# A change to a kernel

A Trainium2 kernel in Tile for eight cores. Each change is traced through the code before it is run; then its result is given, and at the end why.

## The reference

~~~python
import numpy as np
import jax
import jax.numpy as jnp
def _softmax(x, axis=-1):
    return jax.nn.softmax(x, axis=axis)
def _gelu(x):
    return jax.nn.gelu(x, approximate=True)
def _silu(x):
    return jax.nn.silu(x)
def _sigmoid(x):
    return jax.nn.sigmoid(x)
def _layernorm(x, axis=-1, eps=1e-05):
    m = jnp.mean(x, axis=axis, keepdims=True)
    v = jnp.var(x, axis=axis, keepdims=True)
    return (x - m) / jnp.sqrt(v + eps)
def _scatter_add(tgt, idx, src, axis=0):
    return tgt.at[idx].add(src)
def _segment_sum(src, seg, n):
    return jax.ops.segment_sum(src, seg, n)
kernel_name = 'mk_flamingo_gated_d1_seqx_r8_808dc8'
def setup_float32(seed: int=0):
    np.random.seed(seed)
    _w = jnp.asarray
    def _rec_inputs():
        import jax
        import jax.numpy as jnp
        _rk = jax.random.key(0)
        x = 7.22e-05 + 1 * jax.random.normal(jax.random.fold_in(_rk, 1), (2, 512, 128), jnp.float32)
        _lenS = 512 - jax.random.randint(jax.random.fold_in(_rk, 7), (2,), 0, max(1, 512 // 4) + 1, jnp.int32)
        _lenS2 = 32 - jax.random.randint(jax.random.fold_in(_rk, 8), (2,), 0, max(1, 32 // 4) + 1, jnp.int32)
        _ctx_1024P = jax.random.normal(jax.random.fold_in(_rk, 11), (2, 16, 128), jnp.float32)
        _ctx_1024c = jax.random.dirichlet(jax.random.fold_in(_rk, 511), 0.3 * jnp.ones((16,), jnp.float32), (2, 32))
        _ctx_1024t = jnp.einsum('bsk,bkd->bsd', _ctx_1024c, _ctx_1024P)
        _ctx_1024t = _ctx_1024t * jax.lax.rsqrt(jnp.mean(jnp.square(_ctx_1024t)) + 1e-12) * 0.953939
        ctx_1024 = 4.13588e-05 + 0.999923 * (_ctx_1024t + 0.3 * jax.random.normal(jax.random.fold_in(_rk, 611), (2, 32, 128), jnp.float32))
        _g = jax.random.normal(jax.random.fold_in(_rk, 9001), (2, 1), jnp.float32)
        _g = jnp.sign(_g) * jnp.maximum(jnp.abs(_g), 1.0) + (_g == 0) * 1.0
        g_xattn = _g[0]
        g_ffn = _g[1]
        return (x, ctx_1024, g_xattn, g_ffn)
    x, ctx_1024, g_xattn, g_ffn = _rec_inputs()
    def _L0_xattn_setup():
        import jax, jax.numpy as jnp
        import numpy as np
        EMBED = 128
        HEADS = 16
        HEAD_DIM = EMBED // HEADS
        key = jax.random.key(0)
        ks = jax.random.split(key, 10)
        B, N, M = (4, 256, 256)
        s = 1.0 / np.sqrt(EMBED)
        return {'xq': jax.random.normal(ks[0], (B, N, EMBED), jnp.float32), 'xk': jax.random.normal(ks[1], (B, M, EMBED), jnp.float32), 'xv': jax.random.normal(ks[2], (B, M, EMBED), jnp.float32), 'Wq': jax.random.normal(ks[3], (EMBED, EMBED), jnp.float32) * s, 'bq': jnp.zeros((EMBED,), jnp.float32), 'Wk': jax.random.normal(ks[4], (EMBED, EMBED), jnp.float32) * s, 'bk': jnp.zeros((EMBED,), jnp.float32), 'Wv': jax.random.normal(ks[5], (EMBED, EMBED), jnp.float32) * s, 'bv': jnp.zeros((EMBED,), jnp.float32), 'Wo': jax.random.normal(ks[6], (EMBED, EMBED), jnp.float32) * s}
    _L0_xattn_all = _L0_xattn_setup()
    _L0_xattn_in = {k: v for k, v in _L0_xattn_all.items() if k in ('Wq', 'bq', 'Wk', 'bk', 'Wv', 'bv', 'Wo')}
    del _L0_xattn_all
    def _L0_ffn_setup():
        import jax, jax.numpy as jnp
        import numpy as np
        HIDDEN = 128
        INTER = 512
        N_EXPERTS = 8
        TOP_K = 2
        INIT_STD = 0.02
        key = jax.random.key(0)
        ks = jax.random.split(key, 6)
        x = jax.random.normal(ks[0], (2, 128, HIDDEN), dtype=jnp.float32)
        Wg = jax.random.normal(ks[1], (N_EXPERTS, HIDDEN), dtype=jnp.float32) * INIT_STD
        W1 = jax.random.normal(ks[2], (N_EXPERTS, HIDDEN, INTER), dtype=jnp.float32) * INIT_STD
        b1 = jnp.zeros((N_EXPERTS, INTER), dtype=jnp.float32)
        W2 = jax.random.normal(ks[3], (N_EXPERTS, INTER, HIDDEN), dtype=jnp.float32) * INIT_STD
        b2 = jnp.zeros((N_EXPERTS, HIDDEN), dtype=jnp.float32)
        return {'x': x, 'Wg': Wg, 'W1': W1, 'b1': b1, 'W2': W2, 'b2': b2}
    _L0_ffn_all = _L0_ffn_setup()
    _L0_ffn_in = {k: v for k, v in _L0_ffn_all.items() if k in ('Wg', 'W1', 'b1', 'W2', 'b2')}
    del _L0_ffn_all
    return {'x': x, 'ctx_1024': ctx_1024, 'g_xattn': g_xattn, 'g_ffn': g_ffn, 'L0_xattn_Wq': _L0_xattn_in['Wq'], 'L0_xattn_bq': _L0_xattn_in['bq'], 'L0_xattn_Wk': _L0_xattn_in['Wk'], 'L0_xattn_bk': _L0_xattn_in['bk'], 'L0_xattn_Wv': _L0_xattn_in['Wv'], 'L0_xattn_bv': _L0_xattn_in['bv'], 'L0_xattn_Wo': _L0_xattn_in['Wo'], 'L0_ffn_Wg': _L0_ffn_in['Wg'], 'L0_ffn_W1': _L0_ffn_in['W1'], 'L0_ffn_b1': _L0_ffn_in['b1'], 'L0_ffn_W2': _L0_ffn_in['W2'], 'L0_ffn_b2': _L0_ffn_in['b2']}
def reference_float32(x, ctx_1024, g_xattn, g_ffn, L0_xattn_Wq, L0_xattn_bq, L0_xattn_Wk, L0_xattn_bk, L0_xattn_Wv, L0_xattn_bv, L0_xattn_Wo, L0_ffn_Wg, L0_ffn_W1, L0_ffn_b1, L0_ffn_W2, L0_ffn_b2):
    import jax
    import jax.numpy as jnp
    def _L0_xattn_ref(xq, xk, xv, Wq, bq, Wk, bk, Wv, bv, Wo):
        import jax, jax.numpy as jnp
        import numpy as np
        EMBED = 128
        HEADS = 16
        HEAD_DIM = EMBED // HEADS
        B, N, _ = xq.shape
        M = xk.shape[1]
        scale = HEAD_DIM ** (-0.5)
        q = (xq @ Wq.T + bq).reshape(B, N, HEADS, HEAD_DIM).transpose(0, 2, 1, 3)
        k = (xk @ Wk.T + bk).reshape(B, M, HEADS, HEAD_DIM).transpose(0, 2, 1, 3)
        v = (xv @ Wv.T + bv).reshape(B, M, HEADS, HEAD_DIM).transpose(0, 2, 1, 3)
        scores = jnp.einsum('bhnd,bhmd->bhnm', q, k) * scale
        weights = jax.nn.softmax(scores, axis=-1)
        out = jnp.einsum('bhnm,bhmd->bhnd', weights, v)
        out = out.transpose(0, 2, 1, 3).reshape(B, N, EMBED)
        return out @ Wo.T
    def _L0_ffn_ref(x, Wg, W1, b1, W2, b2):
        import jax, jax.numpy as jnp
        import numpy as np
        HIDDEN = 128
        INTER = 512
        N_EXPERTS = 8
        TOP_K = 2
        INIT_STD = 0.02
        orig_shape = x.shape
        xt = x.reshape(-1, HIDDEN)
        T = xt.shape[0]
        logits = xt @ Wg.T
        topk_logits, topk_idx = jax.lax.top_k(logits, TOP_K)
        w = jax.nn.softmax(topk_logits, axis=-1)
        rows = jnp.arange(T)[:, None]
        gates = jnp.zeros((T, N_EXPERTS), xt.dtype).at[rows, topk_idx].add(w)
        h = jnp.einsum('th,ehi->tei', xt, W1) + b1
        h = jax.nn.gelu(h, approximate=False)
        o = jnp.einsum('tei,eih->teh', h, W2) + b2
        y = jnp.einsum('te,teh->th', gates, o)
        return y.reshape(orig_shape)
    x = x + jnp.tanh(g_xattn[0]) * _L0_xattn_ref(_layernorm(x, axis=-1), ctx_1024, ctx_1024, L0_xattn_Wq, L0_xattn_bq, L0_xattn_Wk, L0_xattn_bk, L0_xattn_Wv, L0_xattn_bv, L0_xattn_Wo)
    x = x + jnp.tanh(g_ffn[0]) * _L0_ffn_ref(_layernorm(x, axis=-1), L0_ffn_Wg, L0_ffn_W1, L0_ffn_b1, L0_ffn_W2, L0_ffn_b2)
    return x
_drawn_inputs = setup_float32
def setup_float32(seed=0):
    import zlib
    import numpy as np
    out = dict(_drawn_inputs(seed))
    spreads = {'L0_xattn_bq': (0.0, 0.347),
     'L0_xattn_bk': (0.0, 0.8),
     'L0_xattn_bv': (0.0, 0.1),
     'L0_ffn_b1': (0.0, 0.562),
     'L0_ffn_b2': (0.0, 0.1)}
    factors = {}
    for name, (base, spread) in spreads.items():
        noise = np.random.default_rng([zlib.crc32(name.encode()), seed]).standard_normal(out[name].shape)
        drawn = base * np.exp(spread * noise) if base else spread * noise
        out[name] = jnp.asarray(drawn.astype(out[name].dtype))
    for name, factor in factors.items():
        out[name] = (out[name] * factor).astype(out[name].dtype)
    return out
def setup_inputs():
    return {k: jnp.asarray(v).astype(jnp.bfloat16) for k, v in setup_float32(0).items()}
def reference(**inputs):
    out = reference_float32(**{k: v.astype(jnp.float32) for k, v in inputs.items()})
    return jax.tree.map(lambda v: v.astype(jnp.bfloat16), out)
~~~

## The kernel

This version passes the check below.

~~~python
import numpy as np
import ml_dtypes
from concourse import mybir
import concourse.bass as bass
BF = mybir.dt.bfloat16
F32 = mybir.dt.float32
U32 = mybir.dt.uint32
ACT = mybir.ActivationFunctionType
ALU = mybir.AluOpType
AX = mybir.AxisListType
ENG = mybir.EngineType
def input_shard_spec():
    return {
        "x": (("core_a",), ("core_b", "hbm"), None),
        "ctx_1024": (("core_a",), None, None),
    }
def kernel(tc, ins, outs):
    with tc.sbuf_pool(name="sb", bufs=1) as sb, tc.psum_pool(name="ps", bufs=1) as ps:
        body(tc, ins, outs, sb, ps)
def body(tc, ins, outs, sb, ps):
    nc = tc.nc
    out = outs[0]
    x, ctx = ins["x"], ins["ctx_1024"]
    Wq, Wk, Wv, Wo = (ins["L0_xattn_" + n] for n in ("Wq", "Wk", "Wv", "Wo"))
    bq, bk, bv = (ins["L0_xattn_" + n] for n in ("bq", "bk", "bv"))
    Wg, W1, b1, W2, b2 = (ins["L0_ffn_" + n] for n in ("Wg", "W1", "b1", "W2", "b2"))
    V, A, P, T, SY = nc.vector, nc.scalar, nc.gpsimd, nc.tensor, nc.sync
    every = [sb.tile([128, 512], BF, name="every%d" % h) for h in range(2)]
    with tc.manual_schedule(engines={ENG.PE, ENG.Activation, ENG.DVE, ENG.Pool, ENG.SP}):
        def S(shape, dt, name):
            return sb.tile(shape, dt, name=name)
        allb = ps.tile([128, 8, 512], F32, name="allb")
        def bank(n, dt, name):
            return allb[:, n] if dt == F32 else allb[:, n].bitcast(dt)
        def mm(o, l, r, start, stop):
            return T.matmul(o, l, r, start=start, stop=stop, skip_group_check=True)
        x_sb = S([128, 128], BF, "x_sb")
        ctx_sb = S([128, 128], BF, "ctx_sb")
        wk_sb, wq_sb, wv_sb, wo_sb = (S([128, 128], BF, n) for n in ("wk_sb", "wq_sb", "wv_sb", "wo_sb"))
        bkc, bvc = (S([128, 1], BF, n) for n in ("bkc", "bvc"))
        bqr = S([128, 128], BF, "bqr")
        gc = S([128, 2], BF, "gc")
        b17 = S([128, 4], BF, "b17")
        BR = S([128, 512], BF, "BR")
        wg_sb = S([128, 128], BF, "wg_sb")
        b2s = S([128, 128], BF, "b2s")
        w1_sb = S([128, 8, 512], BF, "w1_sb")
        w2_sb = S([128, 8, 4, 128], BF, "w2_sb")
        dummy = S([128, 512], BF, "dummy")
        ident = S([128, 128], BF, "ident")
        perm = S([128, 2, 16, 4], BF, "perm")
        mask16 = S([128, 16], BF, "mask16")
        em = S([128, 4, 16], BF, "em")
        eps, one, mhalf = (S([128, 1], F32, n) for n in ("eps", "one", "mhalf"))
        A.preload_act_table_set("natural_log_exp_and_others")
        V.memset(dummy[:], 0.0)
        V.memset(ident[:], 0.0)
        V.memset(perm[:], 0.0)
        V.memset(mask16[:], 1.0)
        V.memset(em[:], 1.0)
        V.memset(eps[:], 1e-5)
        V.memset(one[:], 1.0)
        V.memset(mhalf[:], -0.5)
        V.memset(ctx_sb[32:64, :], 0.0)
        V.memset(ctx_sb[64:128, :], 0.0)
        V.memset(bqr[:], 0.0)
        V.memset(BR[:], 0.0)
        V.memset(wg_sb[:], 0.0)
        V.memset(b2s[:], 0.0)
        SY.dma_start(out=x_sb[:], in_=x[0])
        SY.dma_start(out=wk_sb[:], in_=Wk[:, :])
        SY.dma_start(out=ctx_sb[0:32, :], in_=ctx[0])
        SY.dma_start(out=wq_sb[:], in_=Wq[:, :])
        SY.dma_start(out=bkc[:], in_=bk[:].unsqueeze(1))
        SY.dma_start(out=bqr[0:1, :], in_=bq[:].unsqueeze(0))
        SY.dma_start(out=wv_sb[:], in_=Wv[:, :])
        SY.dma_start(out=gc[:, 0:1], in_=ins["g_xattn"][:].unsqueeze(0).to_broadcast([128, 1]))
        SY.dma_start(out=wo_sb[:], in_=Wo[:, :])
        SY.dma_start(out=wg_sb[0:8, :], in_=Wg[:, :])
        SY.dma_start(out=BR[0:8, :], in_=b1[:, :])
        SY.dma_start(out=gc[:, 1:2], in_=ins["g_ffn"][:].unsqueeze(0).to_broadcast([128, 1]))
        SY.dma_start(out=bvc[:], in_=bv[:].unsqueeze(1))
        def load_w1(e, n=2):
            SY.dma_start(out=w1_sb[:, e:e + n, :], in_=W1[e:e + n].rearrange("e h i -> h e i"))
        def load_w2(e):
            SY.dma_start(out=w2_sb[:, e:e + 2], in_=W2[e:e + 2].rearrange("e (p c) h -> p e c h", c=4))
        load_w1(0)
        SY.dma_start(out=b2s[0:8, :], in_=b2[:, :])
        load_w1(2, 4)
        SY.dma_start(out=b17[:], in_=b1[7].rearrange("(p c) -> p c", c=4))
        load_w2(0)
        load_w1(6)
        load_w2(2)
        load_w2(4)
        load_w2(6)
        P.affine_select(out=ident[:], in_=ident[:], compare_op=ALU.not_equal, fill=1.0, base=0,
                        pattern=[[-1, 128]], channel_multiplier=1)
        P.affine_select(out=perm[:], in_=perm[:], compare_op=ALU.not_equal, fill=1.0, base=0,
                        pattern=[[-4, 2], [-8, 16], [-1, 4]], channel_multiplier=1)
        permf = perm[:].rearrange("p h a b -> p (h a b)")
        P.affine_select(out=mask16[:], in_=mask16[:], compare_op=ALU.is_ge, fill=0.0, base=0,
                        pattern=[[-8, 16]], channel_multiplier=1)
        P.affine_select(out=mask16[:], in_=mask16[:], compare_op=ALU.is_ge, fill=0.0, base=7,
                        pattern=[[8, 16]], channel_multiplier=-1)
        kmask = S([128, 16, 32], BF, "kmask")
        P.tensor_copy(kmask[:], mask16[:].unsqueeze(2).to_broadcast([128, 16, 32]))
        P.affine_select(out=em[:], in_=em[:], compare_op=ALU.is_ge, fill=0.0, base=0,
                        pattern=[[128, 4], [-32, 16]], channel_multiplier=1)
        P.affine_select(out=em[:], in_=em[:], compare_op=ALU.is_ge, fill=0.0, base=31,
                        pattern=[[-128, 4], [32, 16]], channel_multiplier=-1)
        ef = S([128, 4, 16, 8], BF, "ef")
        for j in range(4):
            P.tensor_copy(ef[:, j], em[:, j].unsqueeze(2).to_broadcast([128, 16, 8]))
        iota = S([128, 8], U32, "iota")
        P.iota(iota[:], pattern=[[1, 8]], base=0, channel_multiplier=0, allow_small_or_imprecise_dtypes=True)
        tgx, tgf = S([128, 1], F32, "tgx"), S([128, 1], F32, "tgf")
        P.tensor_scalar(tgx[:], gc[:, 0:1], 30.0, None, op0=ALU.min)
        cent = S([128, 128], BF, "cent")
        V.tensor_scalar(cent[:], ident[:], -1.0 / 128, None, op0=ALU.add)
        wb = bank(7, F32, "wb")
        def warm(k, n=512):
            for _ in range(k):
                mm(wb[:, 0:n], dummy[:, 0:128], dummy[:, 0:n], True, True)
        def sel(r, n):
            return ident[:, r:r + 1].to_broadcast([128, n])
        b1v = BR[:].rearrange("e (p c) -> e p c", c=4)
        hbank = (0, 2, 4, 6, 3, 7, 5, 2)
        obank = (1, 0) * 4
        hp = {e: allb[:, b] for e, b in enumerate(hbank)}
        started = {7}
        def prefill(e, cs=(0, 1, 2, 3)):
            for c in cs:
                mm(hp[e][:, 128 * c:128 * c + 128], b1v[:, :, c], sel(e, 128), e not in started, False)
                started.add(e)
        warm(4)
        warm(2, 128)
        st1 = S([128, 6], F32, "st1")
        V.bn_stats(st1[:], x_sb[:])
        mv1 = S([128, 2], F32, "mv1")
        V.bn_aggr(mv1[:], st1[:])
        ln1 = S([128, 1], F32, "ln1")
        r1 = S([128, 1], BF, "r1")
        xc = S([128, 128], BF, "xc")
        V.tensor_scalar(xc[:], x_sb[:], mv1[:, 0:1], None, op0=ALU.subtract)
        t0 = bank(0, BF, "t0")
        T.transpose(t0[:, 0:128], wk_sb[:], ident[:])
        warm(1, 128)
        t1 = bank(3, BF, "t1")
        T.transpose(t1[:, 0:128], ctx_sb[:], ident[:])
        wkT = S([128, 128], BF, "wkT")
        A.activation(ln1[:], mv1[:, 1:2], ACT.Ln, bias=eps[:])
        A.copy(wkT[:], t0[:, 0:128])
        sd1 = S([128, 1], BF, "sd1")
        A.activation(sd1[:], ln1[:], ACT.Exp, scale=0.5)
        A.activation(r1[:], ln1[:], ACT.Exp, scale=-0.5)
        t3 = bank(1, F32, "t3")
        mm(t3[:, 0:128], xc[:], permf, True, True)
        warm(2, 128)
        t2 = bank(2, BF, "t2")
        T.transpose(t2[:, 0:128], wq_sb[:], ident[:])
        ctxT = S([128, 4, 32], BF, "ctxT")
        V.tensor_copy(ctxT[:], t1[:, 0:32].unsqueeze(1).to_broadcast([128, 4, 32]))
        wqT = S([128, 128], BF, "wqT")
        V.tensor_copy(wqT[:], t2[:, 0:128])
        xcT = S([128, 128], BF, "xcT")
        A.copy(xcT[:], t3[:, 0:128])
        kt = bank(0, F32, "kt")
        mm(kt[:, 0:32], wkT[:], ctxT[:, 0], True, True)
        rb = bank(4, F32, "rb")
        sdp = bank(5, F32, "sdp")[:, 0:128]
        mm(sdp, sd1[:].to_broadcast([128, 128]), permf, True, True)
        mm(rb[:, 0:128], r1[:].to_broadcast([128, 128]), permf, True, True)
        sdr = S([128, 128], BF, "sdr")
        V.tensor_copy(sdr[:], sdp)
        warm(2, 128)
        ktb = S([128, 32], BF, "ktb")
        A.activation(ktb[:], kt[:, 0:32], ACT.Identity, bias=bkc[:])
        rbs = S([128, 128], F32, "rbs")
        A.copy(rbs[:], rb[:, 0:128])
        q0 = bank(1, F32, "q0")
        mm(q0[:, 0:128], wqT[:], xcT[:], True, False)
        mm(q0[:, 0:128], bqr[:], sdr[:], False, True)
        warm(1, 128)
        KB = S([128, 16, 32], BF, "KB")
        KBf = KB[:].rearrange("p h m -> p (h m)")
        def mask_k(i):
            V.tensor_tensor(KB[:, 8 * i:8 * i + 8], ktb[:].unsqueeze(1).to_broadcast([128, 8, 32]),
                            kmask[:, 8 * i:8 * i + 8], op=ALU.mult)
        mask_k(0)
        seen = S([128, 1], F32, "seen")
        V.tensor_copy(seen[:], rbs[:, 0:1])
        qT = S([128, 128], BF, "qT")
        V.tensor_tensor(qT[:], q0[:, 0:128], rbs[:], op=ALU.mult)
        mask_k(1)
        nm = S([128, 16], BF, "nm")
        pT = S([128, 512], BF, "pT")
        v4 = bank(6, F32, "v4")
        v4b = S([128, 128], BF, "v4b")
        t5 = bank(5, BF, "t5")
        T.transpose(t5[:, 0:128], wv_sb[:], ident[:])
        xtp = v4[:, 384:512]
        mm(xtp, x_sb[:], permf, True, False)
        wvT = S([128, 128], BF, "wvT")
        A.copy(wvT[:], t5[:, 0:128])
        A.activation(tgx[:], tgx[:], ACT.Exp, scale=2.0)
        s0, s1 = bank(2, F32, "s0"), bank(1, F32, "s1")
        mm(s0[:, 0:128], qT[:], KBf[:, 0:128], True, True)
        mm(s1[:, 0:128], qT[:], KBf[:, 128:256], True, True)
        mm(s1[:, 128:384], qT[:], KBf[:, 256:512], False, True)
        for g, sg in enumerate((s0[:, 0:128], s1[:, 0:128], s1[:, 128:256], s1[:, 256:384])):
            V.tensor_reduce(nm[:, 4 * g:4 * g + 4], sg.rearrange("p (h m) -> p h m", h=4), AX.X, ALU.max, negate=True)
        sT = [bank(b, F32, "sT")[:, 0:128] for b in (0, 4, 5, 7)]
        for g in range(3):
            mm(sT[g], KBf[:, 128 * g:128 * g + 128], qT[:], True, False)
        mm(v4[:, 0:128], ctxT[:].rearrange("p j m -> p (j m)"), wvT[:], False, True)
        mm(sT[3], KBf[:, 384:512], qT[:], True, False)
        A.activation(tgx[:], tgx[:], ACT.Ln, bias=one[:])
        A.activation(tgx[:], tgx[:], ACT.Exp, scale=-1.0)
        P.tensor_scalar(tgx[:], tgx[:], -2.0, 1.0, op0=ALU.mult, op1=ALU.add)
        P.tensor_scalar(tgf[:], gc[:, 1:2], 30.0, None, op0=ALU.min)
        A.copy(v4b[:], v4[:, 0:128])
        xw = bank(3, F32, "xw")
        wgp, wop = xw[:, 0:64].bitcast(BF), xw[:, 128:384]
        mm(wop[:, 0:128], wo_sb[:], cent[:], True, False)
        mm(wop[:, 128:256], wo_sb[:], ident[:], False, False)
        VB = S([128, 4, 128], BF, "VB")
        V.tensor_tensor(VB[:], v4b[:].unsqueeze(1).to_broadcast([128, 4, 128]),
                        ef[:].rearrange("p j h d -> p j (h d)"), op=ALU.mult)
        xT = S([128, 128], BF, "xT")
        V.tensor_copy(xT[:], xtp)
        for g in range(4):
            for h in range(4):
                T.matmul(sT[g][32 * h:32 * h + 32, :], nm[:, 4 * g + h:4 * g + h + 1].to_broadcast([128, 32]), ident[:],
                         start=False, stop=True, tile_position=(0, 32 * h), skip_group_check=True)
            A.activation(pT[:, 128 * g:128 * g + 128], sT[g], ACT.Exp, scale=8 ** -0.5)
        T.transpose(wgp, wg_sb[:], ident[:])
        wgT = S([128, 8], BF, "wgT")
        V.tensor_copy(wgT[:], wgp[:, 0:8])
        x2c, x2r = bank(7, F32, "x2c"), bank(1, F32, "x2r")
        V.memset(x2c[:, 128:129], (128 * 1e-5) ** 0.5)
        A.activation(tgf[:], tgf[:], ACT.Exp, scale=2.0)
        smp, otp = bank(2, F32, "smp"), bank(4, F32, "otp")
        cw, b1c = S([128, 8], BF, "cw"), S([128, 8], F32, "b1c")
        def sums(j):
            mm(smp[:, 0:128], ef[:, j].rearrange("p h d -> p (h d)"), pT[:, 128 * j:128 * j + 128], j == 0, j == 3)
        def heads(j):
            mm(otp[:, 0:128], VB[:, j], pT[:, 128 * j:128 * j + 128], j == 0, j == 3)
        sums(0)
        prefill(0)
        sums(1)
        sums(2)
        sums(3)
        A.activation(smp[:, 0:128], smp[:, 0:128], ACT.Ln)
        mm(v4[:, 256:264], cent[:], wgT[:], False, True)
        mm(v4[:, 272:280], b1v[:, :, 0], ident[:, 0:8], False, True)
        for j in range(4):
            heads(j)
        woT = S([128, 264], BF, "woT")
        V.tensor_scalar(woT[:, 0:256], wop[:, 0:256], tgx[:], None, op0=ALU.mult)
        V.tensor_copy(cw[:], v4[:, 256:264])
        rsm = S([128, 128], F32, "rsm")
        A.activation(rsm[:], smp[:, 0:128], ACT.Exp, scale=-1.0)
        A.activation(tgf[:], tgf[:], ACT.Ln, bias=one[:])
        A.activation(tgf[:], tgf[:], ACT.Exp, scale=-1.0)
        P.tensor_scalar(tgf[:], tgf[:], -2.0, 1.0, op0=ALU.mult, op1=ALU.add)
        hg = S([128, 1], F32, "hg")
        P.tensor_scalar(hg[:], tgf[:], 0.5, None, op0=ALU.mult)
        bvb = bvc[:].to_broadcast([128, 128])
        x2t = allb[:, 3, 0:128]
        mm(x2c[:, 0:128], xT[:], cent[:], True, False)
        mm(x2r[:, 0:128], xT[:], ident[:], True, False)
        mm(x2t, cent[:], xT[:], True, False)
        mm(v4[:, 264:272], wo_sb[:], cw[:], False, True)
        mm(x2r[:, 128:136], xT[:], cw[:], False, False)
        prefill(6, (1, 2, 3))
        mm(x2c[:, 0:128], bvb, woT[:, 0:128], False, False)
        mm(x2t, woT[:, 0:128], bvb, False, False)
        prefill(1)
        oT = S([128, 128], BF, "oT")
        V.tensor_tensor(oT[:], otp[:, 0:128], rsm[:], op=ALU.mult)
        V.tensor_scalar(woT[:, 256:264], v4[:, 264:272], tgx[:], None, op0=ALU.mult)
        V.tensor_copy(b1c[:], v4[:, 272:280])
        mm(x2c[:, 0:128], oT[:], woT[:, 0:128], False, True)
        mm(x2t, woT[:, 0:128], oT[:], False, True)
        mm(x2r[:, 0:136], bvb, woT[:, 128:264], False, False)
        mm(x2r[:, 0:136], oT[:], woT[:, 128:264], False, False)
        prefill(2)
        sq = S([128, 129], F32, "sq")
        ss = S([128, 1], F32, "ss")
        A.activation(sq[:], x2c[:, 0:129], ACT.Square, scale=128 ** -0.5, accum_out=ss[:])
        A.preload_act_table_set("gelu_and_others")
        lg = S([128, 8], F32, "lg")
        x2ts = S([128, 128], F32, "x2ts")
        V.tensor_copy(x2ts[:], x2t)
        V.tensor_copy(lg[:], x2r[:, 128:136])
        top = S([128, 8], F32, "top")
        V.max(top[:], lg[:])
        x2s = S([128, 128], F32, "x2s")
        V.tensor_copy(x2s[:], x2r[:, 0:128])
        r2 = S([128, 1], BF, "r2")
        P.tensor_tensor(r2[:], ss[:], mhalf[:], op=ALU.pow)
        prefill(3)
        prefill(4)
        rb2 = hp[6][:, 0:128]
        mm(rb2, r2[:].to_broadcast([128, 128]), ident[:], False, True)
        prefill(5)
        ob = [allb[:, obank[e], 128 * (e // 2):][:, 0:128] for e in range(8)]
        def bias2(e):
            mm(ob[e], sel(e, 128), b2s[:], e < 2, False)
        for e in range(0, 8, 2):
            bias2(e)
        idx = S([128, 8], U32, "idx")
        V.max_index(idx[:], top[:], lg[:])
        dl, dr = S([128, 1], F32, "dl"), S([128, 1], F32, "dr")
        V.tensor_scalar(dl[:], top[:, 0:1], top[:, 1:2], -0.5, op0=ALU.subtract, op1=ALU.mult)
        m12 = S([128, 2, 8], F32, "m12")
        V.tensor_tensor(m12[:], iota[:].unsqueeze(1).to_broadcast([128, 2, 8]),
                        idx[:, 0:2].unsqueeze(2).to_broadcast([128, 2, 8]), op=ALU.is_equal)
        xmT = S([128, 128], BF, "xmT")
        V.tensor_tensor(dr[:], dl[:], r2[:], op=ALU.mult)
        V.tensor_tensor(xmT[:], rb2, x2ts[:], op=ALU.mult)
        mh = S([128, 2, 8], F32, "mh")
        V.tensor_scalar(mh[:], m12[:], hg[:], None, op0=ALU.mult)
        md, ms, G = (S([128, 8], F32, n) for n in ("md", "ms", "G"))
        V.tensor_tensor(md[:], mh[:, 1], mh[:, 0], op=ALU.subtract)
        V.tensor_tensor(ms[:], mh[:, 1], mh[:, 0], op=ALU.add)
        V.tensor_copy(rb2, b1c[:, 6:7].to_broadcast([128, 128]))
        th = S([128, 1], F32, "th")
        hT = {e: S([128, 512], BF, "hT%d" % e) for e in range(8)}
        def up(e, cs=(0, 1, 2, 3)):
            w1v = w1_sb[:, e, :].rearrange("k (p c) -> k p c", c=4)
            for c in cs:
                mm(hp[e][:, 128 * c:128 * c + 128], w1v[:, :, c], xmT[:], False, c == 3)
            if 3 in cs:
                A.activation(hT[e][:], hp[e][:], ACT.Gelu)
        acc = [x2s]
        mine = S([128, 128], BF, "mine")
        def down(e):
            for c in range(4):
                mm(ob[e], hT[e][:, 128 * c:128 * c + 128], w2_sb[:, e, c], False, c == 3)
            na = mine if e == 7 else S([128, 128], F32, "acc%d" % e)
            V.scalar_tensor_tensor(na[:], ob[e], G[:, e:e + 1], acc[0][:], op0=ALU.mult, op1=ALU.add)
            acc[0] = na
        A.activation(th[:], dr[:], ACT.Tanh)
        up(0)
        V.scalar_tensor_tensor(G[:], md[:], th[:], ms[:], op0=ALU.mult, op1=ALU.add)
        up(1)
        def bias1(cs):
            n = len(cs)
            V.tensor_copy(hp[7][:, 128 * cs[0]:128 * (cs[0] + n)].rearrange("p (c t) -> p c t", c=n),
                          b17[:, cs[0]:cs[0] + n].unsqueeze(2).to_broadcast([128, n, 128]))
        up(2)
        up(3)
        up(4, (0,))
        down(0)
        for e in range(1, 8, 2):
            bias2(e)
        bias1((0, 1))
        down(1)
        bias1((2,))
        up(4, (1, 2, 3))
        down(2)
        bias1((3,))
        up(5)
        down(3)
        up(6)
        down(4)
        up(7)
        down(5)
        down(6)
        down(7)
    with tc.collective(replica_groups=[list(range(8))], shared_outs=[e[:] for e in every], sems=2) as cc:
        for h in range(2):
            n = cc.remote_dma_broadcast_einops(every[h][:], mine[64 * h:64 * h + 64, :], remote_sem=cc.sems[h],
                                               repeat="R (a b) f -> S (R a) (b f)", sizes={"b": 4})
        for h in range(2):
            cc.wait_inc(cc.sems[h], n, acquire=[every[h][:]])
    of = out[:, :, :].flatten().rearrange("(p h f) -> h p f", p=128, h=2)
    nc.sync.dma_start(out=of[0], in_=every[0][:])
    nc.sync.dma_start(out=of[1], in_=every[1][:])
~~~

## The check

Each version is built for the chip and then run in the instruction-level simulator with its race detector on. The run must end, and the outputs must be finite and agree with the reference within bounds. A version can fail by a data race, a semaphore race, a deadlock, NaN or inf, wrong values, a read of memory that it has not written, or a refusal by the build. The simulator fills memory that was never written with NaN and refuses most reads of bytes that still belong to an earlier tile. Tile gives a tile its slot at its first write; tiles of one tag take their slots in the order in which the code first writes them, while other ready work may be reordered; a deadlock over slots is found when the kernel is built. The race detector takes semaphore waits and drains, with what follows from them, as order. Queue order serves between TensorE's matmuls and transposes, except in the row-tile case below; on another engine it does not order a compute instruction's write after an earlier compute instruction's read, whatever the distance. It also counts as data races, when nothing orders them, two engines on one PSUM bank and 32-partition quadrant, reads included; two matmuls from different row tiles of one tiling mode into one bank and quadrant; and two Pool instructions in which different Q7 cores both read or both write the same 16 partitions, the cores being counted from each operand's start partition. A wait on an engine's compute instruction covers its earlier compute instructions. Most reads of SBUF or PSUM bytes last written under another tensor's name are refused, padding included.

## Change 1, to the kernel above

~~~diff
--- before.py
+++ after.py
@@ -289,12 +289,11 @@
         ss = S([128, 1], F32, "ss")
         A.activation(sq[:], x2c[:, 0:129], ACT.Square, scale=128 ** -0.5, accum_out=ss[:])
         A.preload_act_table_set("gelu_and_others")
-        lg = S([128, 8], F32, "lg")
+        lg = x2r[:, 128:136]
         x2ts = S([128, 128], F32, "x2ts")
         V.tensor_copy(x2ts[:], x2t)
-        V.tensor_copy(lg[:], x2r[:, 128:136])
         top = S([128, 8], F32, "top")
-        V.max(top[:], lg[:])
+        V.max(top[:], lg)
         x2s = S([128, 128], F32, "x2s")
         V.tensor_copy(x2s[:], x2r[:, 0:128])
         r2 = S([128, 1], BF, "r2")
@@ -310,15 +309,17 @@
         for e in range(0, 8, 2):
             bias2(e)
         idx = S([128, 8], U32, "idx")
-        V.max_index(idx[:], top[:], lg[:])
+        V.max_index(idx[:], top[:], lg)
         dl, dr = S([128, 1], F32, "dl"), S([128, 1], F32, "dr")
         V.tensor_scalar(dl[:], top[:, 0:1], top[:, 1:2], -0.5, op0=ALU.subtract, op1=ALU.mult)
         m12 = S([128, 2, 8], F32, "m12")
         V.tensor_tensor(m12[:], iota[:].unsqueeze(1).to_broadcast([128, 2, 8]),
                         idx[:, 0:2].unsqueeze(2).to_broadcast([128, 2, 8]), op=ALU.is_equal)
         xmT = S([128, 128], BF, "xmT")
+        for h in range(2):
+            V.tensor_tensor(xmT[:, 64 * h:64 * h + 64], rb2[:, 64 * h:64 * h + 64], x2ts[:, 64 * h:64 * h + 64],
+                            op=ALU.mult)
         V.tensor_tensor(dr[:], dl[:], r2[:], op=ALU.mult)
-        V.tensor_tensor(xmT[:], rb2, x2ts[:], op=ALU.mult)
         mh = S([128, 2, 8], F32, "mh")
         V.tensor_scalar(mh[:], m12[:], hg[:], None, op0=ALU.mult)
         md, ms, G = (S([128, 8], F32, n) for n in ("md", "ms", "G"))
@@ -329,8 +330,11 @@
         hT = {e: S([128, 512], BF, "hT%d" % e) for e in range(8)}
         def up(e, cs=(0, 1, 2, 3)):
             w1v = w1_sb[:, e, :].rearrange("k (p c) -> k p c", c=4)
-            for c in cs:
-                mm(hp[e][:, 128 * c:128 * c + 128], w1v[:, :, c], xmT[:], False, c == 3)
+            n = 64 if e == 0 else 128
+            for h in range(128 // n):
+                for c in cs:
+                    mm(hp[e][:, 128 * c + n * h:128 * c + n * h + n], w1v[:, :, c], xmT[:, n * h:n * h + n],
+                       False, c == 3)
             if 3 in cs:
                 A.activation(hT[e][:], hp[e][:], ACT.Gelu)
         acc = [x2s]
~~~

### Trace

1. The diff, hunk by hunk.
   - Hunk 1: `lg` stops being an SBUF tile. It becomes `x2r[:, 128:136]`, fp32, PSUM bank 1, columns 128..135. The copy into SBUF is gone, and `V.max` reads PSUM.
   - Hunk 2: `V.max_index` takes the same PSUM view. `xmT` is written in two 64-column halves, ahead of `dr`.
   - Hunk 3: `up(0)` runs eight matmuls of 64 columns in place of four of 128. The other experts keep n = 128.

2. Operand legality of `V.max(top[:], lg)`. It has one input, fp32, 8 elements in PSUM, with output in SBUF. The Trainium skill's PSUM page lets VectorE read PSUM at any element-aligned address, with at most one tensor input from PSUM. Column 128 is byte 512 of the bank, which is aligned. `V.max_index(idx[:], top[:], lg)` has `top` in SBUF and `lg` in PSUM, so again one PSUM tensor. Neither operand is illegal.

3. Who writes `lg` before `V.max`? These write bank 1, columns 128..135:
   - `mm(x2r[:, 128:136], xT[:], cw[:], False, False)`
   - the two `mm(x2r[:, 0:136], ...)` with `bvb` and `oT`.

   The start comes from `mm(x2r[:, 0:128], xT[:], ident[:], True, False)`, which clears the bank's bits. The first write to 128..135 therefore overwrites and the two later ones add. The logits are complete when `V.max` comes, and the dependence on the last matmul is the one the deleted copy had. `top` gets the right eight values.

4. Does anything write those columns between `V.max` and `V.max_index`? The code between them, in order:
   - `V.tensor_copy(x2s[:], x2r[:, 0:128])` reads bank 1.
   - `P.tensor_tensor(r2[:], ...)` touches SBUF only.
   - `prefill(3)`, `prefill(4)`, `prefill(5)` go to `hbank` 6, 3, 7.
   - `mm(rb2, ...)` goes to bank 5.
   - `for e in range(0, 8, 2): bias2(e)` is the remaining one.

   `obank = (1, 0) * 4`, so every even expert lies in bank 1. `ob[e] = allb[:, obank[e], 128 * (e // 2):][:, 0:128]` gives e = 0 → columns 0..127, e = 2 → 128..255, e = 4 → 256..383, e = 6 → 384..511. Expert 2's accumulator covers 128..135, which is exactly `lg`.

5. Values written there. `mm(ob[e], sel(e, 128), b2s[:], e < 2, False)`: e = 0 has start True and clears the has_written bits of the whole bank 1 on all four quadrants. For e = 2 start is False, but the bits are clear, so it overwrites. The stationary operand is column 2 of the identity broadcast to 128, hence row t, column j becomes `b2[2, j]`. After the loop `lg` holds `b2[2, 0:8]`, the same for all tokens.

6. Could the read still see the old logits? In the text `bias2` stands ahead of `V.max_index(idx[:], top[:], lg)`. Both name bytes of `allb`, so the tracked relation is a read after a write: `max_index` follows `bias2(2)`. It is not a write after a read that would hold the matmul back. Before the change the order was harmless, because the deleted `V.tensor_copy(lg[:], x2r[:, 128:136])` had saved the logits in SBUF. The dependence orders the pair, so this is not an unordered access, and the bytes have been written under the same tensor, so no NaN or foreign-tile read arises.

7. Effect downstream. `max_index` seeks each token's `top[:, 0:8]` among `b2[2, 0:8]`. Those are bias values of spread 0.1, unrelated to the token's logits, so matches are not to be expected. The Trainium skill does not say what index an unmatched value gets. Whatever it is, it no longer depends on the right expert. `m12` compares `idx` with `iota` 0..7, giving either all zeros or the same wrong experts. `mh`, `md`, `ms` and `G` follow. If all zero, `G` is 0 and the output is `x2s` alone; otherwise wrong experts are weighted. `tanh(g_ffn)` has |g| ≥ 1, so at least 0.76 of an FFN term with `b1` of spread 0.562 and `b2` of 0.1 is lost or exchanged. That is of the order of a tenth or more of the unit-sized x. The results stay finite.

8. The `xmT` halves. For h = 0, 1 the reads are `rb2[:, 0:64]`, `rb2[:, 64:128]` and the same columns of `x2ts`; the writes are disjoint and cover 0..127. Each has one PSUM input and one SBUF input. `x2ts` is written earlier by `V.tensor_copy(x2ts[:], x2t)`. The later `V.tensor_copy(rb2, b1c...)` still follows both halves in the text. `dr` needs `dl` and `r2`, both written above it. Nothing fails here.

9. `up(0)` with n = 64. h = 0, c = 0 writes columns 0..63; h = 0, c = 3 writes 384..447; h = 1, c = 3 writes 448..511. The eight pieces cover bank 0 once. All have start False after `prefill(0)` set the bits over 0..511, so they add. The stop flag on c == 3 has no effect in hardware by the skill's PSUM page. Rows stay 128 and the row tile is unchanged. The Gelu read follows all eight. For e ≥ 1, `range(128 // 128)` is one trip with the old columns.

10. Weighing. The split of `xmT` and `up(0)` holds. The `lg` alias is overwritten by `bias2(2)` before `max_index` on every schedule that honours the dependences, because the text itself puts the write first. A build refusal or a race is less likely, since operands are legal and bank 1 accesses are tracked. The forecast is finite output with wrong gates.

Verdict before the run: it gives wrong values (chance of passing: 3 in 100).

### Result

The version gave wrong values.

~~~text
AssertionError: relative error 1.148084e-01 > 2e-2
assert 0.11480839026095149 < 0.02
~~~

## Trying a fix

Steps 4 to 6 already found it: `bias2(2)` precedes `V.max_index(idx[:], top[:], lg)`, which fits the relative error 1.148084e-01 against 2e-2. A repair can finish that read before the even `bias2` calls; moving their loop down keeps `lg` in PSUM.

~~~diff
--- before.py
+++ after.py
@@ -307,8 +307,8 @@
         def bias2(e):
             mm(ob[e], sel(e, 128), b2s[:], e < 2, False)
+        idx = S([128, 8], U32, "idx")
+        V.max_index(idx[:], top[:], lg)
         for e in range(0, 8, 2):
             bias2(e)
-        idx = S([128, 8], U32, "idx")
-        V.max_index(idx[:], top[:], lg)
         dl, dr = S([128, 1], F32, "dl"), S([128, 1], F32, "dr")
         V.tensor_scalar(dl[:], top[:, 0:1], top[:, 1:2], -0.5, op0=ALU.subtract, op1=ALU.mult)
~~~

Both reads of `lg` and the copy to `x2s` now precede the first `bias2` write to bank 1, so each becomes a read that the write waits for. VectorE reaches `V.max_index` without needing any later TensorE result, so no cycle arises. The even `bias2` calls still precede `down(0)`. The split of `xmT` and `up(0)` covers every column once. A race hidden behind the wrong values is the small remaining risk. Chance of passing: 94 in 100.

The patched version passed the check.

The pass bears out that the index search has to read `lg` before the even `bias2` calls overwrite it; the patched version was not run on a chip. The patch cures the fault and keeps every part of the change. Of the even calls only `bias2(2)` writes the columns of `lg`, so a repair need not move them all, as the patch does: moving `bias2(2)` alone below the search would also protect those columns. No run tried that.

## Why change 1 failed

The rule comes from the code: a view of PSUM holds its value only until the next write to those columns under any name, and its last reader has to stand before that write. The PSUM page's rule on cleared bits explains why the value is replaced rather than added to. Before the change, the copy into SBUF protected the late `V.max_index`. A chip following the failing order would also route tokens wrongly.

The trace in hindsight. Steps 4 to 6 decided it, and the patched version, which alters only the order of the index search and the even `bias2` calls, bears them out. Step 7's estimate of "a tenth or more" fits the measured error; the index for an unmatched value, which that step left open, stays open. Steps 8 and 9 on the halved `xmT` and `up(0)` hold: the patched version keeps both. A slip is in step 4, whose list "in order" puts `prefill(5)` ahead of `mm(rb2, ...)`; the code has it after, and nothing turns on it.

To carry over. When a copy out of PSUM is replaced by a view of the bank, list every later write to those columns under any name, and check that the last reader of the view stands before the first of them.
